# A change to a kernel

A Trainium2 kernel in Tile for eight cores. Each change is traced through the code before it is run; then its result is given, and at the end why.

## The inputs

From the reference program:

~~~python
kernel_name = 'mk_conv_attn_hybrid_d2_conv_nchw256_r4_58e235'
~~~

The reference program's inputs, by name, type and shape, before any split over the cores:

~~~text
x: bfloat16 [16, 64, 56, 56]
L0_conv_w1: bfloat16 [16, 64, 1, 1]
L0_conv_w2: bfloat16 [16, 16, 3, 3]
L0_conv_w3: bfloat16 [64, 16, 1, 1]
L0_conv_g1: bfloat16 [1, 16, 1, 1]
L0_conv_b1: bfloat16 [1, 16, 1, 1]
L0_conv_g2: bfloat16 [1, 16, 1, 1]
L0_conv_b2: bfloat16 [1, 16, 1, 1]
L0_conv_g3: bfloat16 [1, 64, 1, 1]
L0_conv_b3: bfloat16 [1, 64, 1, 1]
L1_attn_Wqkv: bfloat16 [64, 192]
L1_attn_Wproj: bfloat16 [64, 64]
L1_attn_bproj: bfloat16 [64]
L1_ffn_gate_w: bfloat16 [64, 8]
L1_ffn_gate_b: bfloat16 [8]
L1_ffn_w1: bfloat16 [8, 64, 256]
L1_ffn_b1: bfloat16 [8, 256]
L1_ffn_w2: bfloat16 [8, 256, 64]
L1_ffn_b2: bfloat16 [8, 64]
~~~

## The kernel

This version passes the check below. Lines that stand in the diff are not repeated here, as marked.

~~~python
import numpy as np
import ml_dtypes
from concourse import bass, mybir
from concourse.replica_groups import get_cc_xor_peer_info
from concourse.libnrt import logical_to_physical_core_id, get_dma_mask_from_physical
F32 = mybir.dt.float32
BF = mybir.dt.bfloat16
ACT = mybir.ActivationFunctionType
ALU = mybir.AluOpType
AX = mybir.AxisListType
BIG = -1.0e30
CAP = 7840
def input_shard_spec():
    return {"x": (("core_a", "core_b", "hbm"), None, None, None)}
def _constants():
    a = np.arange(128)
    img, c = a // 64, a % 64
    bf, f32 = {}, {}
    ident = np.eye(128)
    same = (img[:, None] == img[None, :]).astype(np.float64)
    bf["ident"] = ident
    bf["cbd"] = ident - same / 64
    bf["obd"] = same / 64
    bf["ones"] = same
    bf["tri"] = same * (c[:, None] <= c[None, :])
    rep = np.zeros((128, 128)); rep[:16] = np.tile(np.eye(16), (1, 8)); bf["rep16"] = rep
    d = np.zeros((128, 128)); d[:64] = np.tile(np.eye(64), (1, 2)); bf["dup64"] = d
    d = np.zeros((128, 128)); d[:64] = np.tile(np.eye(64) - 1 / 64, (1, 2)); bf["cdup"] = d
    bf["m1"] = np.repeat((img[:, None] == np.arange(2)[None, :]).astype(float), 16, axis=1)
    bf["m2"] = (a[:, None] // 16 == a[None, :] // 16).astype(float)
    jj, ii = a // 32, (a // 16) % 2
    m3 = np.zeros((128, 4, 128))
    for j in range(4):
        m3[:, j, :] = (jj[:, None] == j) * (ii[:, None] == img[None, :])
    bf["m3"] = m3.reshape(128, 512)
    i_, j_ = np.arange(64)[:, None], np.arange(64)[None, :]
    mask = np.where((i_ - j_ >= 0) & (i_ - j_ <= 32), 0.0, BIG)
    bf["maskS"] = np.tile(mask, (2, 8))
    mt = np.zeros((128, 128)); mt[:64] = np.tile(mask.T, (1, 2)); bf["maskT"] = mt
    sel = np.zeros((128, 14, 128))
    for w in range(7):
        for hq in range(2):
            sel[:64, w * 2 + hq, :] = np.tile(np.eye(64), (1, 2))
            for im in range(2):
                sel[64 + w * 4 + hq * 2 + im, w * 2 + hq, :] = img == im
    bf["selm"] = sel.reshape(128, 14 * 128)
    ho = np.zeros((128, 4, 128))
# ... lines 48 to 55 stand in the diff
    f32["Lall"] = ((a[:, None] == 0) | (a[:, None] == 64)) * np.ones((128, 128))
    f32["hmask"] = np.stack([(c // 16 == h) * 1.0 for h in range(4)], axis=1)
# ... lines 58 to 65 stand in the diff
    for k, v in d.items():
        off[k] = (o, o + v.shape[1]); o += v.shape[1]; cols.append(v)
    return np.concatenate(cols, axis=1).astype(dt), off
DBG = None
def kernel(tc, ins, outs):
    nc = tc.nc
    cb, cf = _constants()
    cbn, ob = _pack(cb, ml_dtypes.bfloat16)
    cfn, of = _pack(cf, np.float32)
    cbd_ = nc.inline_tensor(cbn, name="cbconst")
    cfd_ = nc.inline_tensor(cfn, name="cfconst")
# ... lines 77 to 88 stand in the diff
        CB = pt([128, cbn.shape[1]], BF, "CB")
        CF = pt([128, cfn.shape[1]], F32, "CF")
        nc.gpsimd.dma_start(out=CB[:], in_=cbd_[:, :])
        nc.gpsimd.dma_start(out=CF[:], in_=cfd_[:, :])
        def B(k):
            return CB[:, ob[k][0]:ob[k][1]]
        def Fc(k):
            return CF[:, of[k][0]:of[k][1]]
# ... lines 97 to 135 stand in the diff
        ev4 = pt([128, 8, 8], F32, "ev4")
        lands = [pt([128, 7, 448], BF, f"land{c}") for c in range(7)]
        nc.scalar.preload_act_table_set("natural_log_exp_and_others")
        cc = ctx.enter_context(tc.collective(replica_groups=[list(range(8))],
                                             shared_outs=[ev1[:], ev2[:], ev3[:], ev4[:]] + [l[:] for l in lands],
                                             sems=11))
        def exchange(i, ev, st):
# ... lines 143 to 150 stand in the diff
            nc.tensor.matmul(ps[:, 16:160], lhsT=CB[0:16, ob["rep16"][0]:ob["rep16"][1]], rhs=w2r[:].rearrange("p o t -> p (o t)"), start=True, stop=True)
            w3rep = C.tile([64, 8, 16], BF, name="w3rep")
            nc.vector.tensor_copy(w3rep[:], w3r[:].rearrange("c (a p) -> c a p", a=1).to_broadcast([64, 8, 16]))
            nc.tensor.matmul(ps[:, 160:288], lhsT=w3rep[:].rearrange("c b p -> c (b p)"), rhs=CB[0:64, ob["dup64"][0]:ob["dup64"][1]], start=True, stop=True)
            nc.tensor.matmul(ps[:, 288:292], lhsT=CB[0:16, ob["rep16"][0]:ob["rep16"][1]], rhs=v16[:], start=True, stop=True)
            nc.tensor.matmul(ps[:, 292:295], lhsT=CB[0:64, ob["dup64"][0]:ob["dup64"][1]], rhs=v64[:], start=True, stop=True)
            vec = pt([128, 7], F32, "vec")
            sg = C.tile([128, 288], BF, name="sg")
            nc.scalar.activation(sg[:], ps[:, 0:288], ACT.Sign)
            nc.vector.tensor_copy(vec[:], ps[:, 288:295])
            w1x = C.tile([128, 2, 16], BF, name="w1x")
            nc.vector.tensor_tensor(w1x[:], sg[:, 0:16].rearrange("k (a p) -> k a p", a=1).to_broadcast([128, 2, 16]), B("m1").rearrange("k (a p) -> k a p", a=2), op=ALU.mult)
            w2x = C.tile([128, 9, 128], BF, name="w2x")
            for t in range(9):
                nc.vector.tensor_tensor(w2x[:, t, :].rearrange("k (b o) -> k b o", b=8),
                                        sg[:, 16:160].rearrange("k (a o t) -> k a o t", a=1, t=9)[:, :, :, t].to_broadcast([128, 8, 16]),
                                        B("m2").rearrange("k (b o) -> k b o", b=8), op=ALU.mult)
            w3x = C.tile([128, 4, 128], BF, name="w3x")
            nc.vector.tensor_tensor(w3x[:], sg[:, 160:288].rearrange("k (a o) -> k a o", a=1).to_broadcast([128, 4, 128]), B("m3").rearrange("k (a o) -> k a o", a=4), op=ALU.mult)
            s1 = C.tile([128, 58, 56], BF, name="s1")
            nc.vector.memset(s1[:, 0, :], 0.0)
            nc.vector.memset(s1[:, 57, :], 0.0)
            for i in range(4):
                nc.scalar.activation(s1[:, 1 + 14 * i:15 + 14 * i, :].rearrange("p r c -> p (r c)"), x[:, 784 * i:784 * (i + 1)], ACT.Sign)
            y1 = PC.tile([128, 2, 512], F32, name="y1")
            for h in range(2):
                for j in range(4):
                    nc.tensor.matmul(y1[32 * j:32 * j + 32, h, 0:448], lhsT=w1x[:].rearrange("k a p -> k (a p)"),
                                     rhs=s1[:, 14 * j + 8 * h:14 * j + 8 * h + 8, :].rearrange("p r c -> p (r c)"), start=True, stop=True,
                                     tile_position=(0, 32 * j))
            def payload(i, views):
                n = len(views)
                bs = C.tile([128, n, 6], F32, name=f"bs{i}")
                for k, v in enumerate(views):
                    nc.vector.bn_stats(bs[:, k, :], v)
                mv = C.tile([128, 2], F32, name=f"mv{i}")
                nc.vector.bn_aggr(mv[:], bs[:])
                st = C.tile([128, 2], F32, name=f"st{i}")
                nc.vector.tensor_copy(st[:, 0:1], mv[:, 0:1])
                nc.vector.scalar_tensor_tensor(st[:, 1:2], mv[:, 0:1], mv[:, 0:1], mv[:, 1:2], op0=ALU.mult, op1=ALU.add)
                return st
            def moments(i, ev, E, pm=None):
                if pm is None:
                    pm = PW.tile([128, 16], F32, name=f"pm{i}", tag="pwt")[:]
                nc.tensor.matmul(pm, lhsT=Fc(E), rhs=ev[:].rearrange("p r f -> p (r f)"), start=True, stop=True)
                g = C.tile([128, 2], F32, name=f"gm{i}")
                nc.vector.tensor_reduce(g[:], pm.rearrange("p (r f) -> p f r", f=2), axis=AX.X, op=ALU.add)
                var = C.tile([128, 1], F32, name=f"var{i}")
                m2 = C.tile([128, 1], F32, name=f"m2{i}")
                nc.vector.tensor_tensor(m2[:], g[:, 0:1], g[:, 0:1], op=ALU.mult)
                nc.vector.tensor_tensor(var[:], g[:, 1:2], m2[:], op=ALU.subtract)
                lnv = C.tile([128, 1], F32, name=f"lnv{i}")
                nc.scalar.activation(lnv[:], var[:], ACT.Ln, bias=Fc("eps"))
                return g, lnv
            def signform(i, ev, gc):
                g, lnv = moments(i, ev, "E1")
                sig = C.tile([128, 1], F32, name=f"sig{i}")
                nc.scalar.activation(sig[:], lnv[:], ACT.Exp, scale=0.5)
                gm = C.tile([128, 1], F32, name=f"gmm{i}")
                nc.vector.tensor_tensor(gm[:], g[:, 0:1], vec[:, gc:gc + 1], op=ALU.mult)
                bias = C.tile([128, 1], F32, name=f"bias{i}")
                nc.vector.scalar_tensor_tensor(bias[:], sig[:], vec[:, gc + 1:gc + 2], gm[:], op0=ALU.mult, op1=ALU.subtract)
                return bias
            st1 = payload(1, [y1[:, 0, 56:448], y1[:, 1, 0:392]])
            exchange(0, ev1, st1)
            pa = PW.tile([128, 512], F32, name="pa", tag="pwt")
            nc.tensor.matmul(pa[:, 0:192], lhsT=CB[0:64, ob["cdup"][0]:ob["cdup"][1]], rhs=wqkv[:], start=True, stop=True)
            nc.tensor.matmul(pa[:, 192:200], lhsT=CB[0:64, ob["cdup"][0]:ob["cdup"][1]], rhs=gwr[:], start=True, stop=True)
            wq = pt([128, 128], BF, "wq")
            wk = pt([128, 128], BF, "wk")
            wv = pt([128, 2, 64], BF, "wv")
            gw = pt([128, 2, 8], BF, "gw")
            for tl in (wq, wk, wv, gw):
                nc.vector.memset(tl[:], 0.0)
            for i in range(2):
                s = slice(64 * i, 64 * i + 64)
                nc.scalar.mul(wq[s, s], pa[s, 0:64], 0.25)
# ... lines 228 to 241 stand in the diff
            for h in range(2):
                nc.scalar.activation(y1s[:, 8 * h:8 * h + 8, 1:57], y1[:, h, 0:448].rearrange("p (r c) -> p r c", c=56), ACT.Sign, bias=bias1[:], scale=vec[:, 0:1])
            nc.vector.memset(y1s[0:32, 0, :], 0.0)
            nc.vector.memset(y1s[96:128, 15, :], 0.0)
            y2 = PC.tile([128, 2, 512], F32, name="y2")
            for h in range(2):
                for t in range(9):
                    dy, dx = t // 3, t % 3
                    nc.tensor.matmul(y2[:, h, 0:392].rearrange("p (r c) -> p r c", c=56), lhsT=w2x[:, t, :], rhs=y1s[:, 7 * h + dy:7 * h + dy + 7, dx:dx + 56], start=(t == 0), stop=(t == 8))
            st2 = payload(2, [y2[:, 0, 0:392], y2[:, 1, 0:392]])
            exchange(1, ev2, st2)
            bias2 = signform(2, ev2, 2)
            y2s = C.tile([128, 2, 392], BF, name="y2s")
            for h in range(2):
                nc.scalar.activation(y2s[:, h, :], y2[:, h, 0:392], ACT.Sign, bias=bias2[:], scale=vec[:, 2:3])
        with tc.psum_pool(name="p3", bufs=1) as P3:
            y3 = [P3.tile([128, 512], F32, name=f"y3_{k}") for k in range(8)]
            for k in range(8):
                nc.tensor.matmul(y3[k][:, 0:392], lhsT=w3x[:, k // 2, :], rhs=y2s[:, k % 2, :], start=True, stop=True)
            st3 = payload(3, [y[:, 0:392] for y in y3])
            exchange(2, ev3, st3)
            g3, lnv3 = moments(3, ev3, "E3", y3[0][:, 400:416])
            sc3 = C.tile([128, 1], F32, name="sc3")
            nc.scalar.activation(sc3[:], lnv3[:], ACT.Exp, scale=-0.5)
            nc.vector.tensor_tensor(sc3[:], sc3[:], vec[:, 4:5], op=ALU.mult)
            nb3 = C.tile([128, 1], F32, name="nb3")
            nc.vector.tensor_tensor(nb3[:], sc3[:], g3[:, 0:1], op=ALU.mult)
# ... lines 269 to 336 stand in the diff
                    n = min(2, nw - wp) * 256
                    nc.tensor.matmul(S[:, wp * 256:wp * 256 + n], lhsT=B("ident"), rhs=CB[:, ob["maskS"][0]:ob["maskS"][0] + n], start=True, stop=False, skip_group_check=True)
                for wi in range(nw):
# ... lines 340 to 506 stand in the diff
~~~

## The check

Each version is built for the chip and then run in the instruction-level simulator with its race detector on. The run must end, and the outputs must be finite and agree with the reference within bounds. A version can fail by a data race, a semaphore race, a deadlock, NaN or inf, wrong values, a read of memory that it has not written, or a refusal by the build. The simulator fills memory that was never written with NaN and refuses most reads of bytes that still belong to an earlier tile. Tile gives a tile its slot at its first write; tiles of one tag take their slots in the order in which the code first writes them, while other ready work may be reordered; a deadlock over slots is found when the kernel is built. The race detector takes semaphore waits and drains, with what follows from them, as order. Queue order serves between TensorE's matmuls and transposes, except in the row-tile case below; on another engine it does not order a compute instruction's write after an earlier compute instruction's read, whatever the distance. It also counts as data races, when nothing orders them, two engines on one PSUM bank and 32-partition quadrant, reads included; two matmuls from different row tiles of one tiling mode into one bank and quadrant; and two Pool instructions in which different Q7 cores both read or both write the same 16 partitions, the cores being counted from each operand's start partition. A wait on an engine's compute instruction covers its earlier compute instructions. Most reads of SBUF or PSUM bytes last written under another tensor's name are refused, padding included.

## Change 1, to the kernel above

~~~diff
--- before.py
+++ after.py
@@ -48,8 +48,16 @@
     for h in range(4):
         ho[:, h, :] = same * ((c // 16) == h)[None, :]
     bf["hones"] = ho.reshape(128, 512)
-    bf["ocol"] = np.stack([(img == 0) / 64.0, (img == 1) / 64.0], axis=1)
     bf["id2"] = np.tile(np.eye(64), (2, 1))
+    uc = np.zeros((128, 2, 128))
+    for im in range(2):
+        for b in range(2):
+            cc_ = np.eye(64) - 1 / 64; cc_[:, 63] = 0
+            uc[64 * im:64 * im + 64, im, 64 * b:64 * b + 64] = cc_
+    bf["ucen"] = uc.reshape(128, 256)
+    dm = np.zeros((128, 64)); dm[:64] = np.eye(64); dm[63, :] = -1; dm[:, 63] = 0
+    bf["dmat"] = dm
+    f32["one63"] = ((c == 63) * 1.0)[:, None]
     f32["E1"] = (a[:, None] % 16 == a[None, :] % 16) / 64.0
     f32["E3"] = (c[:, None] == c[None, :]) / 16.0
     f32["L01"] = (a[:, None] == 0) * (img[None, :] == 1) * 1.0
@@ -58,8 +66,6 @@
     f32["eps"] = np.full((128, 1), 1e-5)
     f32["e8"] = np.tile(8.0 - np.arange(8), (128, 1))
     r = np.ones((128, 8, 49)); r[:, :, 0] = 0; f32["reset"] = r.reshape(128, 392)
-    dl = np.zeros((128, 8)); dl[64:72] = np.eye(8); f32["dl"] = dl
-    nd = np.zeros((128, 8)); nd[64:72] = (1 - np.eye(8)) * BIG; f32["nd"] = nd
     return bf, f32
 def _pack(d, dt):
     off, cols, o = {}, [], 0
@@ -77,12 +83,14 @@
     lt = (np.arange(8)[:, None] > np.arange(8)[None, :]).astype(np.float32)
     ltd = nc.inline_tensor(np.repeat(lt, 8, axis=1), name="ltconst")
     import contextlib
-    with contextlib.ExitStack() as ctx:
+    with contextlib.ExitStack() as ctx, contextlib.ExitStack() as cctx:
         P = ctx.enter_context(tc.sbuf_pool(name="persist", bufs=1))
-        W = ctx.enter_context(tc.sbuf_pool(name="work", bufs=2))
+        C = cctx.enter_context(tc.sbuf_pool(name="conv", bufs=1))
         def pt(shape, dt, name):
             return P.tile(shape, dt, name=name)
-        x = pt([128, 3136], BF, "x")
+        def ct(shape, dt, name):
+            return C.tile(shape, dt, name=name)
+        x = ct([128, 3136], BF, "x")
         xv = ins["x"].rearrange("b c h w -> (b c) (h w)")
         for i, e in enumerate((nc.sync, nc.scalar)):
             e.dma_start(out=x[:, i * 1568:(i + 1) * 1568], in_=xv[:, i * 1568:(i + 1) * 1568])
@@ -97,39 +105,42 @@
         pid = nc.sync.partition_id()
         lt8 = pt([128, 64], F32, "lt8")
         nc.sync.dma_start(out=lt8[:], in_=ltd[bass.ds(pid, 1), :].to_broadcast([128, 64]))
-        w1r = pt([16, 2, 64], BF, "w1r")
-        w2r = pt([16, 16, 9], BF, "w2r")
-        w3r = pt([64, 16], BF, "w3r")
+        w1r = ct([16, 2, 64], BF, "w1r")
+        w2r = ct([16, 16, 9], BF, "w2r")
+        w3r = ct([64, 16], BF, "w3r")
         for i in range(2):
             nc.sync.dma_start(out=w1r[:, i, :], in_=ins["L0_conv_w1"].rearrange("p c a b -> p (c a b)"))
         nc.sync.dma_start(out=w2r[:], in_=ins["L0_conv_w2"].rearrange("o i a b -> i o (a b)"))
         nc.sync.dma_start(out=w3r[:], in_=ins["L0_conv_w3"].rearrange("p c a b -> p (c a b)"))
-        v16 = pt([16, 4], BF, "v16")
-        v64 = pt([64, 3], BF, "v64")
+        v16 = ct([16, 4], BF, "v16")
+        v64 = ct([64, 3], BF, "v64")
         for i, k in enumerate(("L0_conv_g1", "L0_conv_b1", "L0_conv_g2", "L0_conv_b2")):
             nc.scalar.dma_start(out=v16[:, i:i + 1], in_=ins[k].rearrange("a p b c -> p (a b c)"))
         for i, k in enumerate(("L0_conv_g3", "L0_conv_b3")):
             nc.scalar.dma_start(out=v64[:, i:i + 1], in_=ins[k].rearrange("a p b c -> p (a b c)"))
         nc.scalar.dma_start(out=v64[:, 2:3], in_=ins["L1_attn_bproj"].rearrange("(p a) -> p a", a=1))
-        wqkv = pt([64, 192], BF, "wqkv")
+        wqkv = ct([64, 192], BF, "wqkv")
         nc.sync.dma_start(out=wqkv[:], in_=ins["L1_attn_Wqkv"][:, :])
         wpj = pt([128, 128], BF, "wpj")
         nc.vector.memset(wpj[:], 0.0)
         for i in range(2):
             nc.sync.dma_start(out=wpj[i * 64:(i + 1) * 64, i * 64:(i + 1) * 64], in_=ins["L1_attn_Wproj"][:, :])
-        gwr = pt([64, 8], BF, "gwr")
+        gwr = ct([64, 8], BF, "gwr")
         nc.sync.dma_start(out=gwr[:], in_=ins["L1_ffn_gate_w"][:, :])
         gbb = pt([128, 8], BF, "gbb")
         nc.sync.dma_start(out=gbb[:], in_=ins["L1_ffn_gate_b"].rearrange("(a e) -> a e", a=1).to_broadcast([128, 8]))
-        w1f = pt([64, 8, 256], BF, "w1f")
+        w1f = ct([64, 8, 256], BF, "w1f")
         nc.sync.dma_start(out=w1f[:], in_=ins["L1_ffn_w1"].rearrange("e d f -> d e f"))
         w2f = pt([128, 16, 64], BF, "w2f")
-        nc.sync.dma_start(out=w2f[:], in_=ins["L1_ffn_w2"].rearrange("e (c f) d -> f (e c) d", c=2))
-        b1t = pt([72, 256], BF, "b1t")
-        nc.sync.dma_start(out=b1t[64:72, :], in_=ins["L1_ffn_b1"][:, :])
-        b2x = pt([72, 64], BF, "b2x")
+        for f in range(2):
+            nc.sync.dma_start(out=w2f[:, 8 * f:8 * f + 8, :], in_=ins["L1_ffn_w2"][:, 128 * f:128 * f + 128, :].rearrange("e f d -> f e d"))
+        b2x = pt([16, 128], BF, "b2x")
         nc.vector.memset(b2x[:], 0.0)
-        nc.sync.dma_start(out=b2x[64:72, :], in_=ins["L1_ffn_b2"][:, :])
+        for i in range(2):
+            nc.sync.dma_start(out=b2x[8 * i:8 * i + 8, 64 * i:64 * i + 64], in_=ins["L1_ffn_b2"][:, :])
+        w1p = pt([128, 4, 256], BF, "w1p")
+        for b in range(2):
+            nc.sync.dma_start(out=w1p[64 * b + 63:64 * b + 64, :, :], in_=ins["L1_ffn_b1"].rearrange("(a i b) f -> a b i f", a=1, b=2)[:, b])
         ev1 = pt([128, 8, 2], F32, "ev1")
         ev2 = pt([128, 8, 2], F32, "ev2")
         ev3 = pt([128, 8, 2], F32, "ev3")
@@ -143,8 +154,6 @@
             cc.remote_dma_broadcast_einops(ev[:], st[:], remote_sem=cc.sems[i], repeat="R p f -> S p R f")
             cc.wait_inc(cc.sems[i], 16, acquire=[ev[:]])
         t1 = pt([128, 3136], BF, "t1")
-        cctx = contextlib.ExitStack()
-        C = cctx.enter_context(tc.sbuf_pool(name="conv", bufs=1))
         with tc.psum_pool(name="pc", bufs=1) as PC, tc.psum_pool(name="pw", bufs=2) as PW:
             ps = PW.tile([128, 512], F32, name="pwt")
             nc.tensor.matmul(ps[:, 0:16], lhsT=w1r[:].rearrange("p a c -> p (a c)"), rhs=CB[0:16, ob["ident"][0]:ob["ident"][0] + 16], start=True, stop=True)
@@ -228,14 +237,13 @@
                 nc.scalar.copy(wk[s, s], pa[s, 64:128])
                 nc.scalar.copy(wv[s, i, :], pa[s, 128:192])
                 nc.scalar.copy(gw[s, i, :], pa[s, 192:200])
-            w1c = pt([72, 8, 256], BF, "w1c")
-            for q in range(4):
+            for q in range(2):
                 pf = PW.tile([128, 512], F32, name="pf", tag="pwt")
-                nc.tensor.matmul(pf[0:64, :], lhsT=CB[0:64, ob["cdup"][0]:ob["cdup"][0] + 64], rhs=w1f[:, 2 * q:2 * q + 2, :].rearrange("d e f -> d (e f)"), start=True, stop=True)
-                nc.scalar.copy(w1c[0:64, 2 * q:2 * q + 2, :].rearrange("d e f -> d (e f)"), pf[0:64, :])
-            for e in range(8):
-                o1, o2 = of["dl"][0] + e, of["nd"][0] + e
-                nc.vector.tensor_scalar(w1c[64:72, e, :], b1t[64:72, :], CF[64:72, o1:o1 + 1], CF[64:72, o2:o2 + 1], op0=ALU.mult, op1=ALU.add)
+                for i in range(2):
+                    for b in range(2):
+                        nc.tensor.matmul(pf[64 * b:64 * b + 64, 256 * i:256 * i + 256], lhsT=CB[0:64, ob["dmat"][0]:ob["dmat"][1]], rhs=w1f[:, 2 * (2 * q + i) + b, :], start=True, stop=True, tile_position=(0, 64 * b))
+                for b in range(2):
+                    nc.scalar.copy(w1p[64 * b:64 * b + 63, 2 * q:2 * q + 2, :].rearrange("d e f -> d (e f)"), pf[64 * b:64 * b + 63, :])
             bias1 = signform(1, ev1, 0)
             y1s = C.tile([128, 16, 58], BF, name="y1s")
             nc.vector.memset(y1s[:], 0.0)
@@ -269,68 +277,92 @@
             nc.vector.tensor_tensor(nb3[:], vec[:, 5:6], nb3[:], op=ALU.subtract)
             for k in range(8):
                 sl = slice(392 * k, 392 * k + 392)
-                z = W.tile([128, 392], F32, name="z")
+                z = C.tile([128, 392], F32, name="z", bufs=2)
                 nc.scalar.activation(z[:], y3[k][:, 0:392], ACT.Identity, bias=nb3[:], scale=sc3[:])
                 nc.vector.tensor_tensor(z[:], z[:], x[:, sl], op=ALU.add)
                 nc.vector.tensor_scalar(t1[:, sl], z[:], -1.0, 1.0, op0=ALU.max, op1=ALU.min)
         cctx.close()
+        W = ctx.enter_context(tc.sbuf_pool(name="work", bufs=2))
         if DBG:
             DBG(nc, "t1", t1)
-        t2 = pt([128, 3136], BF, "t2")
+        NC = 7
+        V = nc.vector
         mT = [pt([128, 128], BF, f"mT{i}") for i in range(2)]
         mpad = [pt([128, 128], BF, f"mpad{i}") for i in range(2)]
         kbd = [pt([128, 7, 128], BF, f"kbd{i}") for i in range(2)]
-        vex = [pt([128, 7, 576], BF, f"vex{i}") for i in range(2)]
+        vex = [pt([128, 7, 576], BF, f"vex{i}") for i in range(3)]
+        ohbd = pt([128, 49, 16], BF, "ohbd")
         for i in range(2):
-            nc.vector.tensor_copy(mT[i][:], B("maskT"))
+            V.tensor_copy(mT[i][:], B("maskT"))
             nc.gpsimd.memset(mpad[i][:], 0.0)
+        for i in range(2):
             nc.gpsimd.memset(kbd[i][:], 0.0)
+        for i in range(3):
             nc.gpsimd.memset(vex[i][:], 0.0)
-        Gs = pt([128, 49, 9], F32, "Gs")
-        X = [pt([72, 3136], BF, f"X{i}") for i in range(2)]
-        PM = ctx.enter_context(tc.psum_pool(name="pm_", bufs=2))
-        PS = ctx.enter_context(tc.psum_pool(name="ps_", bufs=3))
-        def mm(name="mm"):
-            return PM.tile([128, 448], F32, name="mmt")
+        nc.gpsimd.memset(ohbd[:], 0.0)
+        ohall = pt([128, 49, 8], BF, "ohall")
+        Zall = pt([128, 49], F32, "Zall")
+        kept = pt([128, 49], F32, "kept")
+        outc = [pt([128, 448], BF, f"outc{c}") for c in range(NC)]
+        DR = ctx.enter_context(tc.tile_pool(name="drm", bufs=1, space=bass.MemoryType.DRAM))
+        PM = ctx.enter_context(tc.psum_pool(name="pm_", bufs=4))
+        PS = ctx.enter_context(tc.psum_pool(name="ps_", bufs=2))
+        eps = Fc("eps")
+        D = [dict() for _ in range(NC)]
+        def mm(shape=(128, 448), dt=F32):
+            return PM.tile(list(shape), dt, name="mmt", tag="mmt")
         def big():
             return PS.tile([128, 1024], F32, name="bigt")
-        eps = Fc("eps")
-        for c in range(7):
-            cs = slice(448 * c, 448 * c + 448)
-            u = c % 2
+        def wt(name, shape, dt, bufs):
+            return W.tile(list(shape), dt, name=name, bufs=bufs)
+        def norm1(src, nm):
             p = mm()
-            nc.tensor.matmul(p[:], lhsT=B("cbd"), rhs=t1[:, cs], start=True, stop=True)
-            sq = W.tile([128, 448], BF, name="sq")
+            nc.tensor.matmul(p[:], lhsT=B("cbd"), rhs=src, start=True, stop=True)
+            sq = wt("sq" + nm, [128, 448], BF, 1)
             nc.scalar.activation(sq[:], p[:], ACT.Square)
+            return sq
+        def norm2(src, sq, nm, bufs):
             p = mm()
             nc.tensor.matmul(p[:], lhsT=B("obd"), rhs=sq[:], start=True, stop=True)
-            ln = W.tile([128, 448], F32, name="ln")
+            ln = wt("ln", [128, 448], F32, 2)
             nc.scalar.activation(ln[:], p[:], ACT.Ln, bias=eps)
-            rs = W.tile([128, 448], BF, name="rs")
+            rs = wt("rs", [128, 448], BF, 2)
             nc.scalar.activation(rs[:], ln[:], ACT.Exp, scale=-0.5)
-            xs = W.tile([128, 448], BF, name="xs")
-            nc.vector.tensor_tensor(xs[:], t1[:, cs], rs[:], op=ALU.mult)
+            xs = wt("xs" + nm, [128, 448], BF, bufs)
+            V.tensor_tensor(xs[:], src, rs[:], op=ALU.mult)
+            return xs
+        def csl(c):
+            return slice(448 * c, 448 * c + 448)
+        def A1(c):
+            D[c]["sq"] = norm1(t1[:, csl(c)], "a")
+        def A2(c):
+            D[c]["xs"] = norm2(t1[:, csl(c)], D[c]["sq"], "a", 2)
+        def A3(c):
+            xs = D[c]["xs"]
             pq = mm()
             nc.tensor.matmul(pq[:], lhsT=wq[:], rhs=xs[:], start=True, stop=True)
-            q = W.tile([128, 448], BF, name="q")
+            q = wt("q", [128, 448], BF, 1)
             nc.scalar.copy(q[:], pq[:])
             pk_ = mm()
             nc.tensor.matmul(pk_[:], lhsT=wk[:], rhs=xs[:], start=True, stop=True)
             for i in range(2):
                 s = slice(64 * i, 64 * i + 64)
-                nc.vector.tensor_copy(kbd[u][s, :, s], pk_[s, :].rearrange("p (w j) -> p w j", w=7))
+                V.tensor_copy(kbd[c % 2][s, :, s], pk_[s, :].rearrange("p (w j) -> p w j", w=7))
             pv = mm()
             for w in range(7):
                 for i in range(2):
                     nc.tensor.matmul(pv[64 * i:64 * i + 64, 64 * w:64 * w + 64], lhsT=xs[:, 64 * w:64 * w + 64], rhs=wv[:, i, :], start=True, stop=True, tile_position=(0, 64 * i))
-            vv = vex[u][:].rearrange("p w (h x) -> p w h x", h=4)
+            vv = vex[c % 3][:].rearrange("p w (h x) -> p w h x", h=4)
             for i in range(2):
                 s = slice(64 * i, 64 * i + 64)
                 nc.scalar.copy(vv[s, :, :, 64 * i:64 * i + 16], pv[s, :].rearrange("p (w h d) -> p w h d", w=7, h=4))
-            qe = W.tile([128, 4, 448], BF, name="qe")
+            qe = wt("qe", [128, 4, 448], BF, 2)
             for h in range(4):
                 o = of["hmask"][0] + h
-                nc.vector.tensor_scalar(qe[:, h, :], q[:], CF[:, o:o + 1], None, op0=ALU.mult)
+                (V if h < 3 else nc.gpsimd).tensor_scalar(qe[:, h, :], q[:], CF[:, o:o + 1], None, op0=ALU.mult)
+            D[c]["qe"] = qe
+        def A4(c):
+            qe = D[c]["qe"]
             for b, (w0, nw) in enumerate(((0, 4), (4, 3))):
                 S = big()
                 for wp in range(0, nw, 2):
@@ -340,167 +372,221 @@
                     w = w0 + wi
                     for hq in range(2):
                         for hp in range(2):
-                            nc.tensor.matmul(S[64 * hp:64 * hp + 64, wi * 256 + hq * 128:wi * 256 + hq * 128 + 128], lhsT=qe[:, 2 * hq + hp, 64 * w:64 * w + 64], rhs=kbd[u][:, w, :],
+                            nc.tensor.matmul(S[64 * hp:64 * hp + 64, wi * 256 + hq * 128:wi * 256 + hq * 128 + 128], lhsT=qe[:, 2 * hq + hp, 64 * w:64 * w + 64], rhs=kbd[c % 2][:, w, :],
                                              start=False, stop=True, tile_position=(0, 64 * hp), skip_group_check=True)
-                nc.vector.tensor_reduce(mpad[u][:, 64 + 4 * w0:64 + 4 * (w0 + nw)], S[:, 0:nw * 256].rearrange("p (g j) -> p g j", j=64), axis=AX.X, op=ALU.max, negate=True)
-            ptr = PM.tile([128, 128], BF, name="ptr", tag="mmt")
+                V.tensor_reduce(mpad[c % 2][:, 64 + 4 * w0:64 + 4 * (w0 + nw)], S[:, 0:nw * 256].rearrange("p (g j) -> p g j", j=64), axis=AX.X, op=ALU.max, negate=True)
+        def A5(c):
+            u = c % 2
+            ptr = mm([128, 128], BF)
             nc.tensor.transpose(ptr[:], mpad[u][:], B("ident"))
-            nc.vector.tensor_copy(mT[u][64:128, :], ptr[64:128, :])
-            pT = W.tile([128, 7, 4, 64], BF, name="pT")
+            V.tensor_copy(mT[u][64:128, :], ptr[64:128, :])
+        def A6(c):
+            qe = D[c]["qe"]
+            pT = wt("pT", [128, 7, 4, 64], BF, 2)
             for b, (w0, nw) in enumerate(((0, 4), (4, 3))):
                 S = big()
                 for wi in range(nw):
                     w = w0 + wi
-                    nc.tensor.matmul(S[:, wi * 256:wi * 256 + 256].rearrange("p (h i) -> p h i", h=4), lhsT=kbd[u][:, w, :], rhs=qe[:, :, 64 * w:64 * w + 64], start=True, stop=False, skip_group_check=True)
+                    nc.tensor.matmul(S[:, wi * 256:wi * 256 + 256].rearrange("p (h i) -> p h i", h=4), lhsT=kbd[c % 2][:, w, :], rhs=qe[:, :, 64 * w:64 * w + 64], start=True, stop=False, skip_group_check=True)
                     for hq in range(2):
                         o = ob["selm"][0] + (2 * w + hq) * 128
-                        nc.tensor.matmul(S[:, wi * 256 + hq * 128:wi * 256 + hq * 128 + 128], lhsT=CB[:, o:o + 128], rhs=mT[u][:], start=False, stop=True, skip_group_check=True)
+                        nc.tensor.matmul(S[:, wi * 256 + hq * 128:wi * 256 + hq * 128 + 128], lhsT=CB[:, o:o + 128], rhs=mT[c % 2][:], start=False, stop=True, skip_group_check=True)
                 nc.scalar.activation(pT[:, w0:w0 + nw, :, :].rearrange("p w h i -> p (w h i)"), S[:, 0:nw * 256], ACT.Exp)
-            po = mm()
-            for w in range(7):
-                for h in range(4):
-                    nc.tensor.matmul(po[:, 64 * w:64 * w + 64], lhsT=vex[u][:, w, 128 * h:128 * h + 128], rhs=pT[:, w, h, :], start=(h == 0), stop=(h == 3))
+            D[c]["pT"] = pT
+        def A7(c):
+            pT = D[c]["pT"]
             psm = mm()
             for h in range(4):
                 o = ob["hones"][0] + h * 128
                 nc.tensor.matmul(psm[:].rearrange("p (w i) -> p w i", w=7), lhsT=CB[:, o:o + 128], rhs=pT[:, :, h, :], start=(h == 0), stop=(h == 3))
-            rec = W.tile([128, 448], F32, name="rec")
-            nc.vector.reciprocal(rec[:], psm[:])
-            on = W.tile([128, 448], BF, name="on")
-            nc.vector.tensor_tensor(on[:], po[:], rec[:], op=ALU.mult)
+            po = mm()
+            for w in range(7):
+                for h in range(4):
+                    nc.tensor.matmul(po[:, 64 * w:64 * w + 64], lhsT=vex[c % 3][:, w, 128 * h:128 * h + 128], rhs=pT[:, w, h, :], start=(h == 0), stop=(h == 3))
+            lns = wt("ln", [128, 448], F32, 2)
+            nc.scalar.activation(lns[:], psm[:], ACT.Ln)
+            rec = wt("rec", [128, 448], F32, 1)
+            nc.scalar.activation(rec[:], lns[:], ACT.Exp, scale=-1.0)
+            on = wt("on", [128, 448], BF, 2)
+            V.tensor_tensor(on[:], po[:], rec[:], op=ALU.mult)
+            D[c]["on"] = on
+        def A8(c):
             pp = mm()
-            nc.tensor.matmul(pp[:], lhsT=wpj[:], rhs=on[:], start=True, stop=True)
-            nc.vector.scalar_tensor_tensor(t2[:, cs], pp[:], vec[:, 6:7], t1[:, cs], op0=ALU.add, op1=ALU.add)
-            for i in range(2):
-                nc.sync.dma_start(out=X[i][0:64, cs], in_=t2[64 * i:64 * i + 64, cs])
-            p = mm()
-            nc.tensor.matmul(p[:], lhsT=B("cbd"), rhs=t2[:, cs], start=True, stop=True)
-            sq2 = W.tile([128, 448], BF, name="sq2")
-            nc.scalar.activation(sq2[:], p[:], ACT.Square)
-            pg = PM.tile([128, 7, 9], F32, name="pg", tag="mmt")
+            nc.tensor.matmul(pp[:], lhsT=wpj[:], rhs=D[c]["on"][:], start=True, stop=True)
+            t2 = pt([128, 448], BF, f"t2_{c}")
+            V.scalar_tensor_tensor(t2[:], pp[:], vec[:, 6:7], t1[:, csl(c)], op0=ALU.add, op1=ALU.add)
+            D[c]["t2"] = t2
+        def F1(c):
+            D[c]["sq2"] = norm1(D[c]["t2"][:], "f")
+        def F2(c):
+            D[c]["xs2"] = norm2(D[c]["t2"][:], D[c]["sq2"], "f", 2)
+        def F3(c):
+            xs2 = D[c]["xs2"]
+            pg = mm([128, 7, 8])
             for w in range(7):
                 for i in range(2):
-                    ws = slice(448 * c + 64 * w, 448 * c + 64 * w + 64)
-                    o = ob["ocol"][0] + i
-                    nc.tensor.matmul(pg[64 * i:64 * i + 64, w, 0:8], lhsT=t2[:, ws], rhs=gw[:, i, :], start=True, stop=True, tile_position=(0, 64 * i))
-                    nc.tensor.matmul(pg[64 * i:64 * i + 64, w, 8:9], lhsT=sq2[:, 64 * w:64 * w + 64], rhs=CB[:, o:o + 1], start=True, stop=True, tile_position=(0, 64 * i))
-            nc.vector.tensor_copy(Gs[:, 7 * c:7 * c + 7, :], pg[:])
-        if DBG:
-            DBG(nc, "t2", t2)
-        def g3(name, dt=F32):
-            return pt([128, 49, 8], dt, name)
-        def bc(v):
-            return v.rearrange("p (w a) -> p w a", a=1).to_broadcast([128, 49, 8])
-        V = nc.vector
-        lnv = pt([128, 49], F32, "glnv")
-        nc.scalar.activation(lnv[:], Gs[:, :, 8], ACT.Ln, bias=eps)
-        rsg = pt([128, 49], F32, "rsg")
-        nc.scalar.activation(rsg[:], lnv[:], ACT.Exp, scale=-0.5)
-        sgm = pt([128, 49], F32, "sgm")
-        nc.scalar.activation(sgm[:], lnv[:], ACT.Exp, scale=0.5)
-        lg = g3("lg")
-        V.tensor_tensor(lg[:], Gs[:, :, 0:8], bc(rsg[:]), op=ALU.mult)
-        V.tensor_tensor(lg[:], lg[:], gbb[:].rearrange("p (a e) -> p a e", a=1).to_broadcast([128, 49, 8]), op=ALU.add)
-        mx = pt([128, 49], F32, "mx")
-        V.tensor_reduce(mx[:], lg[:], axis=AX.X, op=ALU.max)
-        oh = g3("oh")
-        V.tensor_tensor(oh[:], lg[:], bc(mx[:]), op=ALU.is_equal)
-        V.tensor_tensor(lg[:], lg[:], bc(mx[:]), op=ALU.subtract)
-        ex = g3("ex")
-        nc.scalar.activation(ex[:], lg[:], ACT.Exp)
-        Z = pt([128, 49], F32, "Z")
-        V.tensor_reduce(Z[:], ex[:], axis=AX.X, op=ALU.add)
-        pr = pt([128, 49], F32, "pr")
-        V.reciprocal(pr[:], Z[:])
-        V.tensor_tensor(oh[:], oh[:], Fc("e8").rearrange("p (a e) -> p a e", a=1).to_broadcast([128, 49, 8]), op=ALU.mult)
-        mx2 = pt([128, 49], F32, "mx2")
-        V.tensor_reduce(mx2[:], oh[:], axis=AX.X, op=ALU.max)
-        ohb = pt([128, 49, 8], BF, "ohb")
-        V.tensor_tensor(ohb[:], oh[:], bc(mx2[:]), op=ALU.is_equal)
-        ohs = pt([128, 49, 8], BF, "ohs")
-        V.tensor_tensor(ohs[:], ohb[:], bc(sgm[:]), op=ALU.mult)
-        pcum = mm()
-        nc.tensor.matmul(pcum[:, 0:392], lhsT=B("tri"), rhs=ohb[:].rearrange("p w e -> p (w e)"), start=True, stop=True)
-        ptot = mm()
-        nc.tensor.matmul(ptot[:, 0:392], lhsT=B("ones"), rhs=ohb[:].rearrange("p w e -> p (w e)"), start=True, stop=True)
-        tot = pt([128, 8, 49], F32, "tot")
-        V.tensor_copy(tot[:], ptot[:, 0:392].rearrange("p (w e) -> p e w", e=8))
-        scn = pt([128, 8, 49], F32, "scn")
-        V.tensor_tensor_scan(scn[:].rearrange("p e w -> p (e w)"), Fc("reset"), tot[:].rearrange("p e w -> p (e w)"), 0.0, op0=ALU.mult, op1=ALU.add)
-        last = pt([128, 8], F32, "last")
-        V.tensor_copy(last[:], scn[:, :, 48])
-        po1 = PM.tile([128, 16], F32, name="po1", tag="mmt")
-        nc.tensor.matmul(po1[:, 0:8], lhsT=Fc("L01"), rhs=last[:], start=True, stop=True)
-        nc.tensor.matmul(po1[:, 8:16], lhsT=Fc("Lall"), rhs=last[:], start=True, stop=True)
-        off = pt([128, 16], F32, "off")
-        V.tensor_copy(off[:], po1[:])
-        cnt = pt([128, 8], F32, "cnt")
-        V.tensor_copy(cnt[:], off[:, 8:16])
-        exchange(3, ev4, cnt)
-        V.tensor_tensor(ev4[:].rearrange("p r e -> p (r e)"), ev4[:].rearrange("p r e -> p (r e)"), lt8[:], op=ALU.mult)
-        base = pt([128, 8], F32, "base")
-        V.tensor_reduce(base[:], ev4[:].rearrange("p r e -> p e r"), axis=AX.X, op=ALU.add)
-        V.tensor_tensor(base[:], base[:], off[:, 0:8], op=ALU.add)
-        V.tensor_tensor(scn[:], scn[:], tot[:], op=ALU.subtract)
-        V.tensor_tensor(scn[:], scn[:], base[:].rearrange("p (e a) -> p e a", a=1).to_broadcast([128, 8, 49]), op=ALU.add)
-        pos = g3("pos")
-        V.tensor_tensor(pos[:], pcum[:, 0:392].rearrange("p (w e) -> p w e", e=8), scn[:].rearrange("p e w -> p w e"), op=ALU.add)
-        V.scalar_tensor_tensor(pos[:], pos[:], float(CAP), ohb[:], op0=ALU.is_le, op1=ALU.mult)
-        kept = pt([128, 49], F32, "kept")
-        V.tensor_reduce(kept[:], pos[:], axis=AX.X, op=ALU.add)
-        V.tensor_tensor(kept[:], kept[:], pr[:], op=ALU.mult)
-        V.tensor_tensor(kept[:], kept[:], rsg[:], op=ALU.mult)
-        if DBG:
-            DBG(nc, "kept", kept)
-        for c in range(7):
-            cs = slice(448 * c, 448 * c + 448)
+                    nc.tensor.matmul(pg[64 * i:64 * i + 64, w, :], lhsT=xs2[:, 64 * w:64 * w + 64], rhs=gw[:, i, :], start=True, stop=True, tile_position=(0, 64 * i))
+            pu = [mm() for i in range(2)]
             for i in range(2):
-                px = mm()
-                for w in range(7):
-                    nc.tensor.matmul(px[64:72, 64 * w:64 * w + 64], lhsT=ohs[:, 7 * c + w, :], rhs=CB[:, ob["ident"][0] + 64 * i:ob["ident"][0] + 64 * i + 64], start=True, stop=True, tile_position=(0, 64))
-                nc.vector.tensor_copy(X[i][64:72, cs], px[64:72, :])
-            dg = W.tile([128, 7, 64], BF, name="dg")
-            nc.vector.tensor_tensor(dg[:], B("id2").rearrange("p (a t) -> p a t", a=1).to_broadcast([128, 7, 64]),
+                o = ob["ucen"][0] + 128 * i
+                nc.tensor.matmul(pu[i][:], lhsT=CB[:, o:o + 128], rhs=xs2[:], start=True, stop=True)
+            u2 = wt("u2", [128, 2, 448], BF, 3)
+            for i in range(2):
+                nc.scalar.activation(u2[:, i, :], pu[i][:], ACT.Identity, bias=Fc("one63"))
+            D[c]["u2"] = u2
+            ws = slice(7 * c, 7 * c + 7)
+            def bc(v):
+                return v.rearrange("p (w a) -> p w a", a=1).to_broadcast([v.shape[0], 7, 8])
+            def be(v):
+                return v.rearrange("p (a e) -> p a e", a=1).to_broadcast([v.shape[0], 7, 8])
+            lg = wt("lg", [128, 7, 8], F32, 2)
+            V.tensor_tensor(lg[:], pg[:], be(gbb[:]), op=ALU.add)
+            mx = wt("mx", [128, 7], F32, 2)
+            V.tensor_reduce(mx[:], lg[:], axis=AX.X, op=ALU.max)
+            oh = wt("oh", [128, 7, 8], F32, 2)
+            V.tensor_tensor(oh[:], lg[:], bc(mx[:]), op=ALU.is_equal)
+            V.tensor_tensor(lg[:], lg[:], bc(mx[:]), op=ALU.subtract)
+            ex = wt("ex", [128, 7, 8], F32, 2)
+            nc.scalar.activation(ex[:], lg[:], ACT.Exp)
+            V.tensor_tensor(oh[:], oh[:], be(Fc("e8")), op=ALU.mult)
+            V.tensor_reduce(mx[:], oh[:], axis=AX.X, op=ALU.max)
+            for i in range(2):
+                s = slice(64 * i, 64 * i + 64)
+                V.tensor_tensor(ohbd[s, ws, 8 * i:8 * i + 8], oh[s], bc(mx[s]), op=ALU.is_equal)
+            V.tensor_tensor(ohall[:, ws, :], oh[:], bc(mx[:]), op=ALU.is_equal)
+            V.tensor_reduce(Zall[:, ws], ex[:], axis=AX.X, op=ALU.add)
+        def F4(c):
+            pr_ = mm([16, 448])
+            for w in range(7):
+                nc.tensor.matmul(pr_[:, 64 * w:64 * w + 64], lhsT=ohbd[:, 7 * c + w, :], rhs=B("id2"), start=True, stop=True)
+            R = wt("R", [16, 448], BF, 4)
+            nc.scalar.copy(R[:], pr_[:])
+            D[c]["R"] = R
+            Rd = DR.tile([16, 448], BF, name=f"Rd{c}")
+            nc.sync.dma_start(out=Rd[:], in_=R[:])
+            mk = wt("mk", [128, 4, 2, 448], BF, 2)
+            for b in range(2):
+                for i in range(2):
+                    src = Rd[8 * i:8 * i + 8, :].rearrange("(z i b) t -> z b i t", z=1, b=2)[:, b].to_broadcast([64, 4, 448])
+                    nc.sync.dma_start(out=mk[64 * b:64 * b + 64, :, i, :], in_=src)
+            D[c]["mk"] = mk
+        def F5(c):
+            mk, u2 = D[c]["mk"], D[c]["u2"]
+            xg = wt("xg", [128, 4, 2, 448], BF, 2)
+            V.tensor_tensor(xg[:].rearrange("p k i t -> p k (i t)"), u2[:].rearrange("p (a i) t -> p a (i t)", a=1).to_broadcast([128, 4, 896]),
+                            mk[:].rearrange("p k i t -> p k (i t)"), op=ALU.mult)
+            mk2 = wt("mk2", [128, 2, 2, 448], BF, 2)
+            nc.gpsimd.tensor_tensor(mk2[:], mk[:, 0:2], mk[:, 2:4], op=ALU.add)
+            D[c]["xg"], D[c]["mk2"] = xg, mk2
+        def F6(c):
+            xg, mk2 = D[c]["xg"], D[c]["mk2"]
+            hm = {}
+            for g in range(2):
+                for f in range(2):
+                    h1 = big()
+                    for i in range(2):
+                        for k in range(2):
+                            nc.tensor.matmul(h1[:, 512 * i:512 * i + 448], lhsT=w1p[:, 2 * g + k, 128 * f:128 * f + 128], rhs=xg[:, 2 * g + k, i, :], start=(k == 0), stop=(k == 1))
+                    hm[g, f] = wt(f"hm{g}{f}", [128, 2, 448], BF, 1)
+                    nc.scalar.activation(hm[g, f][:], h1[:].rearrange("p (i t) -> p i t", i=2)[:, :, 0:448], ACT.Relu)
+            ys = []
+            w2v = w2f[:].rearrange("f a d -> f (a d)")
+            for m in range(2):
+                ym = big()
+                for g in range(2):
+                    for f in range(2):
+                        e = 4 * g + 2 * m
+                        for i in range(2):
+                            nc.tensor.matmul(ym[:, 512 * i:512 * i + 448], lhsT=w2v[:, 512 * f + 64 * e:512 * f + 64 * e + 128], rhs=hm[g, f][:, i, :], start=(g == 0 and f == 0), stop=(g == 1 and f == 1))
+                y = wt(f"ys{m}", [128, 2, 448], BF, 1)
+                V.tensor_tensor(y[:], ym[:].rearrange("p (i t) -> p i t", i=2)[:, :, 0:448], mk2[:, m], op=ALU.mult)
+                ys.append(y)
+            D[c]["ys"] = ys
+        def F7(c):
+            pf = mm()
+            nc.tensor.matmul(pf[:], lhsT=b2x[:], rhs=D[c]["R"][:], start=True, stop=False, skip_group_check=True)
+            for m in range(2):
+                for i in range(2):
+                    nc.tensor.matmul(pf[64 * i:64 * i + 64, :], lhsT=B("id2"), rhs=D[c]["ys"][m][:, i, :], start=False, stop=True, tile_position=(0, 64 * i), skip_group_check=True)
+            yb = wt("yb", [128, 448], BF, 4)
+            nc.scalar.copy(yb[:], pf[:])
+            D[c]["yb"] = yb
+        def F8(c):
+            dg = wt("dg", [128, 7, 64], BF, 1)
+            nc.gpsimd.tensor_tensor(dg[:], B("id2").rearrange("p (a t) -> p a t", a=1).to_broadcast([128, 7, 64]),
                                     kept[:, 7 * c:7 * c + 7].rearrange("p (w a) -> p w a", a=1).to_broadcast([128, 7, 64]), op=ALU.mult)
             pkp = mm()
             nc.tensor.matmul(pkp[:], lhsT=B("ones"), rhs=dg[:].rearrange("p w t -> p (w t)"), start=True, stop=True)
-            pk = W.tile([128, 448], F32, name="pk")
-            nc.scalar.copy(pk[:], pkp[:])
-            y = mm()
-            for ef in range(16):
-                e, f = ef // 2, ef % 2
-                h1 = big()
-                for i in range(2):
-                    nc.tensor.matmul(h1[:, 512 * i:512 * i + 448], lhsT=w1c[:, e, 128 * f:128 * f + 128], rhs=X[i][:, cs], start=True, stop=True)
-                hm = W.tile([128, 2, 448], BF, name="hm", bufs=3)
-                src = h1[:].rearrange("p (i t) -> p i t", i=2)[:, :, 0:448]
-                if ef % 2 == 0:
-                    nc.scalar.activation(hm[:], src, ACT.Relu)
-                else:
-                    nc.vector.tensor_scalar(hm[:], src, 0.0, None, op0=ALU.max)
-                for i in range(2):
-                    nc.tensor.matmul(y[64 * i:64 * i + 64, :], lhsT=w2f[:, ef, :], rhs=hm[:, i, :], start=(ef == 0), stop=False, tile_position=(0, 64 * i), skip_group_check=True)
-            for i in range(2):
-                nc.tensor.matmul(y[64 * i:64 * i + 64, :], lhsT=b2x[:], rhs=X[i][:, cs], start=False, stop=True, tile_position=(0, 64 * i), skip_group_check=True)
-            yk = W.tile([128, 448], F32, name="yk")
-            nc.vector.tensor_tensor(yk[:], y[:], pk[:], op=ALU.mult)
-            nc.vector.tensor_tensor(t2[:, cs], yk[:], t2[:, cs], op=ALU.add)
+            yk = wt("yk", [128, 448], F32, 1)
+            V.tensor_tensor(yk[:], D[c]["yb"][:], pkp[:], op=ALU.mult)
+            V.tensor_tensor(outc[c][:], yk[:], D[c]["t2"][:], op=ALU.add)
+            send(c)
+        def capacity1():
+            pcum = mm()
+            nc.tensor.matmul(pcum[:, 0:392], lhsT=B("tri"), rhs=ohall[:].rearrange("p w e -> p (w e)"), start=True, stop=True)
+            cum = pt([128, 49, 8], F32, "cum")
+            V.tensor_copy(cum[:], pcum[:, 0:392].rearrange("p (w e) -> p w e", e=8))
+            ptot = mm()
+            nc.tensor.matmul(ptot[:, 0:392], lhsT=B("ones"), rhs=ohall[:].rearrange("p w e -> p (w e)"), start=True, stop=True)
+            tot = pt([128, 8, 49], F32, "tot")
+            V.tensor_copy(tot[:], ptot[:, 0:392].rearrange("p (w e) -> p e w", e=8))
+            scn = pt([128, 8, 49], F32, "scn")
+            V.tensor_tensor_scan(scn[:].rearrange("p e w -> p (e w)"), Fc("reset"), tot[:].rearrange("p e w -> p (e w)"), 0.0, op0=ALU.mult, op1=ALU.add)
+            last = pt([128, 8], F32, "last")
+            V.tensor_copy(last[:], scn[:, :, 48])
+            po1 = mm([128, 16])
+            nc.tensor.matmul(po1[:, 0:8], lhsT=Fc("L01"), rhs=last[:], start=True, stop=True)
+            nc.tensor.matmul(po1[:, 8:16], lhsT=Fc("Lall"), rhs=last[:], start=True, stop=True)
+            off = pt([128, 16], F32, "off")
+            V.tensor_copy(off[:], po1[:])
+            cnt = pt([128, 8], F32, "cnt")
+            V.tensor_copy(cnt[:], off[:, 8:16])
+            cc.remote_dma_broadcast_einops(ev4[:], cnt[:], remote_sem=cc.sems[3], repeat="R p f -> S p R f")
+            V.tensor_tensor(scn[:], scn[:], tot[:], op=ALU.subtract)
+            pr = pt([128, 49], F32, "pr")
+            V.reciprocal(pr[:], Zall[:])
+            return cum, scn, off, pr
+        def capacity2(st):
+            cum, scn, off, pr = st
+            cc.wait_inc(cc.sems[3], 16, acquire=[ev4[:]])
+            V.tensor_tensor(ev4[:].rearrange("p r e -> p (r e)"), ev4[:].rearrange("p r e -> p (r e)"), lt8[:], op=ALU.mult)
+            base = pt([128, 8], F32, "base")
+            V.tensor_reduce(base[:], ev4[:].rearrange("p r e -> p e r"), axis=AX.X, op=ALU.add)
+            V.tensor_tensor(base[:], base[:], off[:, 0:8], op=ALU.add)
+            V.tensor_tensor(scn[:], scn[:], base[:].rearrange("p (e a) -> p e a", a=1).to_broadcast([128, 8, 49]), op=ALU.add)
+            V.tensor_tensor(cum[:], cum[:], scn[:].rearrange("p e w -> p w e"), op=ALU.add)
+            V.scalar_tensor_tensor(cum[:], cum[:], float(CAP), ohall[:], op0=ALU.is_le, op1=ALU.mult)
+            V.tensor_reduce(kept[:], cum[:], axis=AX.X, op=ALU.add)
+            V.tensor_tensor(kept[:], kept[:], pr[:], op=ALU.mult)
         ov = outs[0].rearrange("(r b) c h w -> (b c) r (h w)", b=2)
-        for arm in tc.SwitchCoreId([mybir.EngineType.Pool, mybir.EngineType.SP], n=128):
-            me = arm.logical % 8
-            root = arm.logical - me
-            if me == 0:
-                n = 0
-                for r in range(1, 8):
-                    mask = get_dma_mask_from_physical(logical_to_physical_core_id(root + r, arm.node_id_4), logical_to_physical_core_id(root, arm.node_id_4))
-                    n += bin(mask).count("1")
-                nc.sync.dma_start(out=ov[:, 0, :], in_=t2[:])
-                for c in range(7):
-                    cs = slice(448 * c, 448 * c + 448)
+        def send(c):
+            cs = csl(c)
+            for arm in tc.SwitchCoreId([mybir.EngineType.Pool, mybir.EngineType.SP], n=128):
+                me = arm.logical % 8
+                root = arm.logical - me
+                if me == 0:
+                    n = 0
+                    for r in range(1, 8):
+                        mask = get_dma_mask_from_physical(logical_to_physical_core_id(root + r, arm.node_id_4), logical_to_physical_core_id(root, arm.node_id_4))
+                        n += bin(mask).count("1")
+                    nc.sync.dma_start(out=ov[:, 0, cs], in_=outc[c][:])
                     cc.wait_inc(cc.sems[4 + c], n, acquire=[lands[c][:]])
                     nc.sync.dma_start(out=ov[:, 1:8, cs], in_=lands[c][:])
-            else:
-                pr_ = get_cc_xor_peer_info(arm.logical, me, node_id_4=arm.node_id_4)
-                for c in range(7):
-                    cs = slice(448 * c, 448 * c + 448)
-                    cc.remote_dma(lands[c][:, me - 1, :], t2[:, cs], remote_sem=cc.sems[4 + c], pid=pr_.peer_pid, routing_id=pr_.peer_routing_id, dma_engine_mask=pr_.peer_dma_mask)
+                else:
+                    pr_ = get_cc_xor_peer_info(arm.logical, me, node_id_4=arm.node_id_4)
+                    cc.remote_dma(lands[c][:, me - 1, :], outc[c][:], remote_sem=cc.sems[4 + c], pid=pr_.peer_pid, routing_id=pr_.peer_routing_id, dma_engine_mask=pr_.peer_dma_mask)
+        plan = [(F7, 14), (F6, 13), (F5, 12), (F4, 10), (F3, 9), (F2, 8), (F1, 7), (A8, 6), (A7, 5), (A4, 3), (A6, 4), (A3, 2), (A2, 1), (A1, 0), (A5, 3)]
+        cap = None
+        last = max(o for _, o in plan)
+        for step in range(NC + last + 4):
+            if step == 17:
+                capacity2(cap)
+            for c in range(NC):
+                if step == max(15 + c, 17 + c // 2):
+                    F8(c)
+            for fn, o in plan:
+                c = step - o
+                if 0 <= c < NC and fn is not None:
+                    fn(c)
+            if step == 15:
+                cap = capacity1()
~~~

### Trace

1. The hunks in order.
 - Constants: `ocol`, `dl`, `nd` go; `ucen` [128,256], `dmat` [128,64], `one63` [128,1] come.
 - Pools: conv pool C opens early and takes `x` and the raw weights; W opens after `cctx.close()`.
 - Weights: `w2f` order becomes 8f+e; `b2x` becomes [16,128]; `w1p` [128,4,256] replaces `w1c`/`b1t`.
 - Conv: `pf` loop uses `dmat` at column tiles 0 and 64; `z` moves to C with two slots.
 - Main part: stages A1–A8 and F1–F8 run by `plan`; `vex` gets three copies; PM has 4 slots, PS 2; a DRAM pool holds `Rd{c}`.
 - Capacity: the broadcast and the wait on `sems[3]` are split. `send(c)` runs one `SwitchCoreId` per chunk.

2. Constants and w1. `dm[:64]=eye; dm[63,:]=-1; dm[:,63]=0` gives, as lhsT, row m = w1[m]-w1[63] for m<63 and 0 at 63. `ucen` gives the centred token with channel 63 zeroed, in both halves; `one63` sets that row to 1. Centred channels sum to zero, so Σ_{m<63} u_m(w_m−w_63) equals the full product, and row 63 carries the bias. Does `w1p` row 63 get b1? `"(a i b) f -> a b i f"` at `[:, b]` is [1,4,256] with expert 2k+b. The matmul uses `w1f[:, 2 * (2 * q + i) + b, :]`, k=2q+i: the same expert. The scalar copies write 63 rows and the DMA writes the last, so every row is written.

3. The `pf` bank: four matmuls, K=64, all at row 0, disjoint columns or column tiles, none accumulating. A later start clears bits, not data (the Trainium skill, PSUM page). Sound.

4. Space. PSUM: 4×1 bank + 2×2 banks = 8; `P3` has closed. SBUF looks near the limit, so bytes, padded to 32.
 - Persist: CB 5024 columns = 10048; CF 918 columns = 3680; lt8 256, wpj 256, gbb 32, w2f 2048, b2x 256, w1p 2048, ev 448: 19072. lands 43904, t1 6272: 69248. vec 32, wq/wk/wv/gw 800, mT and mpad 1024, kbd 3584, vex 24192: 98880. ohbd 1568, ohall 800, Zall and kept 448, outc 6272, t2 6272, cum/tot/scn 4704, small ones and pr 384: 119328.
 - Work: sq 1792, ln 3584, rs 1792, xs 3584, q 896, qe 7168, pT 7168, rec 1792, on 1792, u2 5376: 34944. lg/oh/ex/mx 1408, R 3584, mk 14336, xg 14336, mk2 7168, hm 7168, ys 3584, yb 3584, dg 896, yk 1792: 92800.
 - Total 212128. The Trainium skill's SBUF page leaves about 224−16 = 208 KiB = 212992. It fits by 864 bytes; any unseen reserve stays a risk. Conv (about 30 KB) is smaller than work and closes before it.

5. Slots, by step s, with the order inside `plan`. Is any older tile still to be read when its slot is wanted?
 - R (4): F4(4) at step 14 wants R(0); F7(0) at 14 precedes F4.
 - mk (2): F4(2) at 12 wants mk(0); F5(0) at 12 precedes.
 - u2 (3): F3(3) at 12 wants u2(0); F5(0) precedes.
 - sq (1): A2 before A1, F2 before F1. ys (1): F7 before F6.
 - qe (2) and kbd: A3(2) at 4 comes after A6(0) at 4. vex: A3(3) at 5 follows A7(0) at 5.
 - yb (4): F7(4) at 18 wants yb(0), read by F8(0) at 17.
 - hm (1): written and read inside one F6. xg, mk2, pT and on are each read one step later, with two slots.
 The `mmt` ring needs at most three together (pg, pu0, pu1), and their readers need no later `mmt`. No cycle.

6. Schedule ends. F8 at max(15+c, 17+c//2): 17,17,18,18,19,20,21; yb(6) is made at step 20, and the range goes to 24. `capacity1` stands after the plan of step 15, where F3(6) runs, so all of `ohall` and `Zall` is written. `capacity2` precedes F8(0) in step 17 and writes `kept`.

7. Routing. `pr_` = ohbdᵀ·id2 gives row 8i+e, token t. `Rd` to `mk`: source `"(z i b) t -> z b i t"` at b is [1,4,448], spread over 64 rows; mk[64b,k,i] is expert 2k+b. Four DMAs fill all of `mk`. Is Rd read after it lands? The DMA page says one queue does not order write and read; Rd is a pool tile, so the wait is Tile's from its tracked accesses. Closed.

8. F6. h1 sums k=0,1 over xg of group g: hidden of the chosen expert if it lies in 4g..4g+3, else zero, bias included. lhsT starts at 512f+64e, which is entry 8f+e of the new `w2f`; 128 columns give experts e, e+1. `mk2[:, m]` = mk[m]+mk[m+2], the experts 2m+b and 4+2m+b, matching e=4g+2m. F7 folds the halves with id2 and adds b2 through R.

9. F7 accumulation: b2x with start=True covers all 128 partitions; the four later matmuls have start=False at column tiles 0 and 64 on row 0, and add where bits are set. K=16 and K=128 both begin at row 0. No row-tile conflict.

10. Operands. Pool gets qe[3], mk2, dg and memsets, all SBUF and starting at partition 0, so the Q7 cores line up. `pg`, `ym`, `pkp` and `po` are each the only PSUM input of their Vector instruction. Halves `oh[s]`, `mx[s]` share a quadrant. h1 and ym columns 448–511 are never read. Relu is filler in every activation set per the ScalarE page; Ln of psm is over positive sums.

11. Scale: u2 is now normalised, so dropping `rsg` from kept and `sgm` from the bias is consistent. Gate logits come from bf16 `xs2`, so a near-tie may flip; t2 was already bf16.

12. Exchange: can the wait be met early or never? `sems[3]` has one broadcast and one wait of 16; no collective call stands between steps 15 and 17. In `send`, core 0 waits on `sems[4 + c]` for n; the others only send, and need nothing from core 0 after the count broadcast. F4's SP DMAs end at step 16. `outc[c]` is one tile per chunk, never rewritten, so the remote read has no later writer.

13. Removed names: w1c, X, Gs, b1t, ocol, dl, nd have no remaining reader. `x` is last read before `cctx.close()`.

14. Weighing: no race, unwritten read or slot cycle was found. The narrow point is SBUF with 864 bytes to spare, and next the seven switches. The riskiest new access is the `mk` load through `Rd`, closed by `nc.sync.dma_start(out=Rd[:], in_=R[:])` on a tracked DRAM tile. The forecast is a pass, with a build refusal over space as the likeliest alternative.

Verdict before the run: it passes the check (chance of passing: 72 in 100).

### Result

The version passed the check.

## Why change 1 passed

A near version was refused by the build:

~~~text
ValueError: Not enough space for pool "work" with 98.5 kb per partition, max_allocated=0 in MemoryType.SB. There was 91.3125 kb per partition left
Pool allocated at kernel.py:285
~~~

From that version to this one:

~~~diff
--- before.py
+++ after.py
@@ -342,5 +342,5 @@
             pq = mm()
             nc.tensor.matmul(pq[:], lhsT=wq[:], rhs=xs[:], start=True, stop=True)
-            q = wt("q", [128, 448], BF, 2)
+            q = wt("q", [128, 448], BF, 1)
             nc.scalar.copy(q[:], pq[:])
             pk_ = mm()
@@ -406,5 +406,5 @@
             lns = wt("ln", [128, 448], F32, 2)
             nc.scalar.activation(lns[:], psm[:], ACT.Ln)
-            rec = wt("rec", [128, 448], F32, 2)
+            rec = wt("rec", [128, 448], F32, 1)
             nc.scalar.activation(rec[:], lns[:], ACT.Exp, scale=-1.0)
             on = wt("on", [128, 448], BF, 2)
@@ -431,5 +431,5 @@
                 o = ob["ucen"][0] + 128 * i
                 nc.tensor.matmul(pu[i][:], lhsT=CB[:, o:o + 128], rhs=xs2[:], start=True, stop=True)
-            u2 = wt("u2", [128, 2, 448], BF, 4)
+            u2 = wt("u2", [128, 2, 448], BF, 3)
             for i in range(2):
                 nc.scalar.activation(u2[:, i, :], pu[i][:], ACT.Identity, bias=Fc("one63"))
@@ -460,5 +460,5 @@
             for w in range(7):
                 nc.tensor.matmul(pr_[:, 64 * w:64 * w + 64], lhsT=ohbd[:, 7 * c + w, :], rhs=B("id2"), start=True, stop=True)
-            R = wt("R", [16, 448], BF, 5)
+            R = wt("R", [16, 448], BF, 4)
             nc.scalar.copy(R[:], pr_[:])
             D[c]["R"] = R
@@ -509,9 +509,9 @@
                 for i in range(2):
                     nc.tensor.matmul(pf[64 * i:64 * i + 64, :], lhsT=B("id2"), rhs=D[c]["ys"][m][:, i, :], start=False, stop=True, tile_position=(0, 64 * i), skip_group_check=True)
-            yb = wt("yb", [128, 448], BF, 6)
+            yb = wt("yb", [128, 448], BF, 4)
             nc.scalar.copy(yb[:], pf[:])
             D[c]["yb"] = yb
         def F8(c):
-            dg = wt("dg", [128, 7, 64], BF, 2)
+            dg = wt("dg", [128, 7, 64], BF, 1)
             nc.gpsimd.tensor_tensor(dg[:], B("id2").rearrange("p (a t) -> p a t", a=1).to_broadcast([128, 7, 64]),
                                     kept[:, 7 * c:7 * c + 7].rearrange("p (w a) -> p w a", a=1).to_broadcast([128, 7, 64]), op=ALU.mult)
~~~

SBUF space is the narrowest place. The near version asked for 98.5 kb in `work` with 91.3125 kb left, 7360 bytes too much, so the build refused it. The differing lines cut slots: `q`, `R` and `dg` lose 896 bytes each, `rec` and `u2` 1792 each, `yb` two of 896. That is 8064 bytes, so `work` falls to 92800 against 93504 left, 704 to spare. Every cut is at least 896 bytes, so undoing any one is refused again by this sum (not run). The rule, that a pool must fit in the bytes left, is the message's.

It is enough that the cuts leave no slot wanted, in code order, before its last read. `q`, `rec` and `dg` are written and last read inside A3, A7 and F8. For `u2` and `R`, `plan` lists the reader before the writer: in step 12 F5(0) reads `u2` before F3(3) takes its slot, and in step 14 F7(0) reads `R` before F4(4). For `yb`, F8(0) in step 17 precedes F7(4) in step 18, by `max(15 + c, 17 + c // 2)`. The build found no deadlock over slots.

The trace in hindsight. The forecast was right. Step 4 decided it: its 92800 bytes for `work` agrees with the message less the 8064 cut. Its "It fits by 864 bytes" is false: 93504 − 92800 is 704. If 208 KiB is the limit, 119488 bytes lie outside `work`, 160 above the trace's 119328; the printed tiles do sum to 119328, and every line left out of the listing stands in the diff, so the 160 likely comes from the tools, not from a tile of the kernel. The rest of the recount holds. Step 1 is wrong that F8 runs by `plan`: F8 is not in that list, and the loop over `c` ahead of it calls F8, at the steps that step 6 gives. Step 5 checks `u2`, `R` and `yb` but leaves out `q`, `rec` and `dg`, which close inside one stage. The doubt over an unseen reserve is settled for the build; the simulator pass settles nothing about the chip.

To carry over. When a pipelined rewrite fills SBUF, total the pool in padded bytes against what is left, then for each tag with fewer slots than tiles check that the last reader of the old tile comes before the write that takes its slot.
